# A change to a kernel

A Trainium2 kernel in raw Bass. Each change is traced through the code before it is run; then its result is given, and at the end why.

## The inputs

The reference program's inputs, by name, type and shape:

~~~text
L0_attn_x: float32 [16, 512, 256]
L0_attn_Wq: float32 [512, 256]
L0_attn_Wkv_down: float32 [64, 256]
L0_attn_Wk_up: float32 [512, 64]
L0_attn_Wv_up: float32 [512, 64]
L0_attn_Wo: float32 [256, 512]
L0_ffn_w_gate: float32 [704, 256]
L0_ffn_w_up: float32 [704, 256]
L0_ffn_w_down: float32 [256, 704]
~~~

## The kernel

This version passes the check below. Parts that the changes do not touch are left out, as marked.

~~~python
from contextlib import ExitStack
import concourse.bass as bass
from concourse import mybir
ALU = mybir.AluOpType
ACT = mybir.ActivationFunctionType
AX = mybir.AxisListType
F32 = mybir.dt.float32
F32R = mybir.dt.float32r
U32 = mybir.dt.uint32
BF16 = mybir.dt.bfloat16
P = 128
BLOCK = 16
EXPONENT = 0x7F800000
MAGIC = 1.5 * 2.0 ** 22
MAGIC_SQUARE = (2.0 ** 22 / 6) ** 0.5
MAGIC_LEAST = 2.0 ** 24 / 3
LEAST_SCALE = 1e-12
SHRINK = 1.0 + 2.0 ** -22
LN_EPS = 1e-5
SCALE_STEPS = 4
ROUND_STEPS = 3
class At:
    def __init__(self, c, k=0, i=None):
        self.c, self.k, self.i = c, k, i
    def plus(self, d):
        return At(self.c + d, self.k, self.i)
    def over(self, n):
        return At(self.c // n, self.k // n, self.i)
    def times(self, n, d=0):
        return At(self.c * n + d, self.k * n, self.i)
    def value(self):
        return self.c if self.i is None else self.i * self.k + self.c
    def n(self, per=1, add=0):
        return self.times(per, add).value()
    def any(self, per=1, add=0):
        return self.i is not None or self.c * per + add > 0
    def within(self, n):
        return self.i is not None or 0 <= self.c < n
def transformer_layer(nc, x, Wq, Wkv_down, Wk_up, Wv_up, Wo, w_gate, w_up, w_down, out):
    B, T, D = x.shape
    R = Wkv_down.shape[0]
    HD = Wq.shape[0]
    DH = 64
    H = HD // DH
    I = w_gate.shape[0]
    PAIRS = H // 2
    QH = 4
    CH = T // P
    KD = D // P
    HALF = I // 2
    IB = [(a, min(P, HALF - a)) for a in range(0, HALF, P)]
    NB = len(IB)
    SLOTS = B * H
    assert R == DH == 64 and H == 2 * CH and T == 512 and KD == 2 and HALF % BLOCK == 0 and NB == 3
    assert B % 2 == 0 and B >= 6
    with ExitStack() as ctx:
        def sb(name, shape, dt=F32):
            return ctx.enter_context(nc.sbuf_tensor(name, shape, dt))
        def sem(name):
            return ctx.enter_context(nc.semaphore(name))
        x_in = sb("x_in", [P, 2, CH, D])
        acc = sb("acc", [P, 2, CH, D])
        xn = sb("xn", [P, 2, D])
        xq = sb("xq", [P, 2, D])
        xt_hi = sb("xt_hi", [P, 2, 2 * KD, T], F32R)
        xt_lo = sb("xt_lo", [P, 2, 2 * KD, T], F32R)
        lat = sb("lat", [P, 2, T], F32R)
        lat1 = sb("lat1", [R + 1, 2, T], F32R)
        lat_tok = sb("lat_tok", [P, 2, CH, R + 2])
        q_hi = sb("q_hi", [P, QH, T], F32R)
        q_lo = sb("q_lo", [R + 1, QH, T], F32R)
        qp_hi = sb("qp_hi", [P, T], F32R)
        qp_lo = sb("qp_lo", [P, T], F32R)
        with nc.sbuf_tensor("weights_in", [P, 3 * CH * T], F32) as stage:
            pflat = stage[:, :]
        probs = sb("probs", [P, 2, CH, T])
        on_hi = sb("on_hi", [P, PAIRS, T], F32R)
        wq_in = sb("wq_in", [P, CH, D])
        on = sb("on", [P, T])
        inv_b = sb("inv_b", [P, T])
        key_sum = sb("key_sum", [P, 2, T])
        on_lo = sb("on_lo", [P, PAIRS, T], F32R)
        hid = sb("hid", [P, 2, HALF])
        hq = sb("hq", [P, 2, NB * P])
        ht_hi = sb("ht_hi", [P, 4, NB, P], F32R)
        ht_lo = sb("ht_lo", [P, 4, NB, P], F32R)
        h_norm = sb("h_norm", [P, HALF])
        x_norm = sb("x_norm", [P, D])
        w_magic = sb("w_magic", [P, 2, HALF], BF16)
        h_magic = sb("h_magic", [P, HALF], BF16)
        x_magic = sb("x_magic", [P, D], BF16)
        NBH, NBX = HALF // BLOCK, D // BLOCK
        h_small = sb("h_small", [P, 2, 4, NBH])
        x_small = sb("x_small", [P, 2, 4, NBX])
        wgu_hi = sb("wgu_hi", [P, KD, 2 * I], F32R)
        wgu_lo = sb("wgu_lo", [P, KD, 2 * I], F32R)
        wd_hi = sb("wd_hi", [P, 2, NB, D], F32R)
        wd_lo = sb("wd_lo", [P, 2, NB, D], F32R)
        wqk_hi = sb("wqk_hi", [P, KD, H * R], F32R)
        wqk_lo = sb("wqk_lo", [P, KD, H * R], F32R)
        wov_hi = sb("wov_hi", [P, PAIRS, D], F32R)
        wov_lo = sb("wov_lo", [P, PAIRS, D], F32R)
        wl_hi = sb("wl_hi", [P, KD, P], F32R)
        wl_lo = sb("wl_lo", [P, KD, P], F32R)
        ident = sb("ident", [P, P])
        row_max = sb("row_max", [P, 2, CH])
        neg_max = sb("neg_max", [CH, 2, P], F32R)
        inv_den = sb("inv_den", [P, 2, T // R])
        stats = sb("stats", [P, 2, 6])
        mean_var = sb("mean_var", [P, 2, 2])
        rstd = sb("rstd", [P, 2, 2])
        minus_half = sb("minus_half", [P, 1])
        aflat = acc[:, :, :, :].rearrange("p a b c -> p (a b c)")
        NR = -(-I // P)
        gate_w = pflat[:, 0:NR * D].rearrange("p (n d) -> p n d", d=D)
        o1 = NR * D
        down_w = pflat[:, o1:o1 + KD * I].rearrange("p (n i) -> p n i", i=I)
        o1 += KD * I
        wk_bd = pflat[:, o1:o1 + PAIRS * P].rearrange("p (n r) -> p n r", r=P)
        o1 += PAIRS * P
        wv_bd = pflat[:, o1:o1 + PAIRS * P].rearrange("p (n r) -> p n r", r=P)
        up_w = aflat[:, 0:NR * D].rearrange("p (n d) -> p n d", d=D)
        latw = aflat[:, NR * D:NR * D + D]
        wq_w = wq_in[:, :, :]
        wo_w = x_in[:, 1, :, :].rearrange("p (n a) d -> p n (a d)", n=KD)
        o1 += PAIRS * P
        wo_t = pflat[:, o1:o1 + PAIRS * D].rearrange("p (n d) -> p n d", d=D)
        inv_rows = nc.dram_tensor("inv_rows", (2, 2, T), F32).ap()
        def psum(name):
            return ctx.enter_context(nc.psum_tensor(name, [P, 512], F32))
        mx = [psum("mx0"), psum("mx1")]
        st = [psum("st0"), psum("st1")]
        po = psum("po")
        m0, m1, m2 = psum("m0"), psum("m1"), psum("m2")
        x_loaded = [[sem(f"x_loaded{b}{c}") for c in range(CH)] for b in range(2)]
        w_loaded = sem("w_loaded")
        f_loaded = [sem(f"{w}_loaded") for w in ("gate", "up", "down")]
        ones_ready = sem("ones_ready")
        const_ready = sem("const_ready")
        zeroed = sem("zeroed")
        w_scales = sem("w_scales")
        w_norm_done = sem("w_norm_done")
        w_square = sem("w_square")
        w_magic_done = sem("w_magic_done")
        w_round = sem("w_round")
        w_grid = sem("w_grid")
        wq_done = sem("wq_done")
        w_psum = sem("w_psum")
        w_hi_done = sem("w_hi_done")
        w_lo_done = sem("w_lo_done")
        x_scales = sem("x_scales")
        x_norm_done = sem("x_norm_done")
        x_square = sem("x_square")
        x_magic_done = sem("x_magic_done")
        x_round = sem("x_round")
        x_grid = sem("x_grid")
        xq_done = sem("xq_done")
        stats_step = sem("stats_step")
        rstd_step = sem("rstd_step")
        xn_done = sem("xn_done")
        xt_psum = sem("xt_psum")
        xt_hi_done = sem("xt_hi_done")
        xt_lo_done = sem("xt_lo_done")
        lat_psum = sem("lat_psum")
        lat_hi_done = sem("lat_hi_done")
        lat_lo_done = sem("lat_lo_done")
        ltok_psum = sem("ltok_psum")
        ltok_part = sem("ltok_part")
        ltok_done = sem("ltok_done")
        q_psum = sem("q_psum")
        q_hi_done = sem("q_hi_done")
        q_lo_done = sem("q_lo_done")
        q_hi_placed = [sem(f"q_hi_placed{b}") for b in range(2)]
        q_lo_placed = [sem(f"q_lo_placed{b}") for b in range(2)]
        mx_psum = sem("mx_psum")
        mx_taken = sem("mx_taken")
        mt_psum = sem("mt_psum")
        neg_done = sem("neg_done")
        neg_placed = [sem(f"neg_placed{b}") for b in range(2)]
        st_psum = sem("st_psum")
        exp_done = sem("exp_done")
        pv_done = sem("pv_done")
        sum_step = sem("sum_step")
        den_psum = sem("den_psum")
        inv_done = sem("inv_done")
        inv_stored = sem("inv_stored")
        inv_spread = sem("inv_spread")
        on_done = sem("on_done")
        on_hi_done = sem("on_hi_done")
        on_lo_done = sem("on_lo_done")
        gate_psum = sem("gate_psum")
        up_psum = sem("up_psum")
        tanh_done = sem("tanh_done")
        silu_done = sem("silu_done")
        hid_done = sem("hid_done")
        h_scales = sem("h_scales")
        h_norm_done = sem("h_norm_done")
        h_square = sem("h_square")
        h_magic_done = sem("h_magic_done")
        h_round = sem("h_round")
        h_grid = sem("h_grid")
        hq_done = sem("hq_done")
        ht_psum = sem("ht_psum")
        ht_hi_done = sem("ht_hi_done")
        ht_lo_done = sem("ht_lo_done")
        down_psum = sem("down_psum")
        down_taken = sem("down_taken")
        res_loaded = [sem(f"res_loaded{c}") for c in range(CH)]
        wov_psum = sem("wov_psum")
        out_done = sem("out_done")
        out_stored = [[sem(f"out_stored{b}{j}") for j in range(2)] for b in range(2)]
        def next_chunk(t):
            n = t.plus(11).over(2)
            return n if t.c % 2 and n.within(B * CH) else None
        def norm_chunk(t):
            return next_chunk(t.plus(1))
        def q_pair(t):
            m = t.plus(3).over(2)
            return m if t.c % 2 and m.within(B * PAIRS) else None
        def lat_seq(t):
            s = t.over(H).plus(1)
            return s if t.c % H == 4 and s.within(B) else None
        def ltok_seq(t):
            s = t.over(H).plus(1)
            return s if t.c % H == 6 and s.within(B) else None
        def weighed_pair(t):
            m = t.plus(-2).over(2)
            return m if t.c % 2 == 0 and m.within(B * PAIRS) else None
        def scaled_pair(t):
            m = t.plus(-3).over(2)
            return m if t.c % 2 and m.within(B * PAIRS) else None
        def split_pair(t):
            return weighed_pair(t.plus(-2))
        def down_chunk(t):
            n = t.plus(-5).over(2)
            return n if t.c % 2 and n.within(B * CH) else None
        def wov_half(t):
            s = t.over(H).plus(-1)
            m = s.times(2, t.c % H - 2)
            return m if t.c % H in (2, 3) and m.within(B * 2) else None
        LEAD = [At(c) for c in range(-12, 0)]
        TAIL = [At(SLOTS + c) for c in range(6)]
        def lead_slots(slot):
            for t in LEAD:
                slot(t)
        def all_slots(eng, slot):
            for c in range(SLOTS):
                slot(At(c))
            for t in TAIL:
                slot(t)
        def early_jobs():
            yield ("lat", None, P, KD * P, wl_hi[:, :, :].rearrange("p k c -> p (k c)"),
                   wl_lo[:, :, :].rearrange("p k c -> p (k c)"), 1.0)
            for k in range(KD):
                yield ("qk", k, P, H * R, wqk_hi[:, k, :], wqk_lo[:, k, :], DH ** -0.5)
            for m in range(0, PAIRS, 2):
                yield ("wo_t", m, P, 2 * D, wo_t[:, m:m + 2, :].rearrange("p a d -> p (a d)"), None, 1.0)
            for m in range(0, PAIRS, 2):
                yield ("ov", m, P, 2 * D, wov_hi[:, m:m + 2, :].rearrange("p a d -> p (a d)"),
                       wov_lo[:, m:m + 2, :].rearrange("p a d -> p (a d)"), 1.0)
        def late_jobs():
            for w, off in ((gate_w, 0), (up_w, I)):
                for n in range(0, NR, 4):
                    for k in range(KD):
                        rows = min(4 * P, I - n * P)
                        a = off + n * P
                        yield ("gu", (w, k, n, rows), P, rows, wgu_hi[:, k, a:a + rows], wgu_lo[:, k, a:a + rows], 1.0)
            for j in range(2):
                for n, (a, w) in enumerate(IB):
                    yield ("down", (j * HALF + a, w), w, D, wd_hi[0:w, j, n, :], wd_lo[0:w, j, n, :], 0.5)
        spare = aflat[:, (NR + 1) * D:(NR + 1) * D + 8 * NBH].rearrange("p (r k b) -> p r k b", r=2, k=4)
        w_small = [h_small[:, 0, :, :], h_small[:, 1, :, :], spare[:, 0, :, :], spare[:, 1, :, :]]
        def w_set(n):
            return h_norm if n % 2 == 0 else on[:, :]
        EARLY = list(early_jobs())
        JOBS = EARLY + list(late_jobs())
        WBANKS = [st[0], st[1], po, m0]
        LOWS = [sum(job[5] is not None for job in JOBS[:n]) for n in range(len(JOBS) + 1)]
        def lead_work(t):
            i = t.c + len(LEAD)
            quants = (min(2 * i, len(WQUANT)), min(2 * i + 2, len(WQUANT)))
            last = [0] * 7 + [len(EARLY)] + [len(EARLY) + 8] * 2 + [len(JOBS)] * 2
            return range(*quants), range(last[i - 1] if i else 0, last[i])
        WQUANT = []
        for w in (gate_w, up_w):
            WQUANT += [(w[:, n, :], min(P, I - n * P), D) for n in range(NR)]
        for n in range(KD):
            WQUANT += [(down_w[:, n, j * HALF:(j + 1) * HALF], P, HALF) for j in range(2)]
        block = ctx.enter_context(nc.Block())
        @block.sync
        def _(sp):
            def load_x(s, c):
                if s.i is None and s.c == 1 and c == 0:
                    sp.wait_ge(w_psum, len(EARLY))
                if s.c >= 2:
                    sp.wait_ge(xn_done, s.plus(-2).n(CH, c + 1))
                sp.dma_start(x_in[:, s.c % 2, c, :], x[s.value(), c * P:(c + 1) * P, :]).then_inc(x_loaded[s.c % 2][c], 16)
            load_x(At(0), 0)
            full = (I // P) * P
            for n, (dst, src) in enumerate(((gate_w, w_gate), (up_w, w_up))):
                sp.dma_start(dst[:, 0:I // P, :], src[0:full, :].rearrange("(n p) d -> p n d", p=P)).then_inc(f_loaded[n], 16)
                sp.dma_start(dst[0:I - full, I // P, :], src[full:I, :]).then_inc(f_loaded[n], 16)
            for c in range(1, CH):
                load_x(At(0), c)
            sp.dma_start(wq_w, Wq.rearrange("(n p) d -> p n d", p=P)).then_inc(w_loaded, 16)
            sp.dma_start(wo_w, Wo.rearrange("(n p) e -> p n e", p=P)).then_inc(w_loaded, 16)
            for u in range(2):
                sp.dma_start(latw[u * R:(u + 1) * R, :], Wkv_down).then_inc(w_loaded, 16)
            sp.wait_ge(zeroed, 1)
            for u in range(2):
                for dst, src in ((wk_bd, Wk_up), (wv_bd, Wv_up)):
                    sp.dma_start(dst[u * DH:(u + 1) * DH, :, u * R:(u + 1) * R],
                                 src.rearrange("(n u p) r -> u p n r", u=2, p=DH)[u]).then_inc(w_loaded, 16)
            sp.dma_start(down_w, w_down.rearrange("(n p) i -> p n i", p=P)).then_inc(f_loaded[2], 16)
            def place_query(m, u):
                h = 2 * m.c % QH + u
                sp.wait_ge(q_hi_done, m.n(1, 1))
                if u and m.over(2).any():
                    sp.wait_ge(st_psum, m.n(2 * CH, -2 * CH))
                for v in range(2):
                    sp.dma_start(q_hi[v * R:(v + 1) * R, h, :].bitcast(F32), qp_hi[u * R:(u + 1) * R, :].bitcast(F32)).then_inc(q_hi_placed[u], 16)
                sp.wait_ge(q_lo_done, m.n(1, 1))
                sp.dma_start(q_lo[0:R, h, :].bitcast(F32), qp_lo[u * R:(u + 1) * R, :].bitcast(F32)).then_inc(q_lo_placed[u], 16)
            def slot(t):
                m = scaled_pair(t)
                if m is not None:
                    sp.wait_ge(inv_done, m.n(1, 1))
                    sp.dma_start(inv_rows[m.c % 2].rearrange("v (p j) -> (v p) j", p=R), inv_den[:, m.c % 2, :]).then_inc(inv_stored, 16)
                u = t.plus(1)
                if u.within(SLOTS):
                    sp.wait_ge(neg_done, u.n(1, 1))
                    sp.dma_start(q_lo[R:R + 1, u.c % QH, :].bitcast(F32), neg_max[:, u.c % 2, :].bitcast(F32)).then_inc(neg_placed[u.c % 2], 16)
                if m is not None:
                    sp.wait_ge(inv_stored, m.n(16, 16))
                    for v in range(2):
                        sp.dma_start(inv_b[v * R:(v + 1) * R, :],
                                     inv_rows[m.c % 2, v:v + 1, :].broadcast_to([R, T])).then_inc(inv_spread, 16)
                m = wov_half(t.plus(-1))
                if m is not None:
                    s, j = m.over(2), m.c % 2
                    if t.i is None:
                        sp.wait_ge(out_done, m.n(1, 1))
                    sp.dma_start(out[s.value(), j * 2 * P:(j + 1) * 2 * P, :].rearrange("(c p) d -> p c d", p=P),
                                 acc[:, s.c % 2, 2 * j:2 * j + 2, :]).then_inc(out_stored[s.c % 2][j], 16)
                m = q_pair(t)
                if m is not None:
                    place_query(m, 0)
                d = t.over(2)
                if t.c % 2 == 0 and d.within(B * CH):
                    s, c = d.over(CH), d.c % CH
                    if d.c == 0:
                        sp.wait_ge(w_psum, len(JOBS))
                        sp.wait_ge(wq_done, len(WQUANT))
                    if s.c >= 2:
                        sp.wait_ge(out_stored[s.c % 2][c // 2], s.over(2).n(16))
                    sp.dma_start(acc[:, s.c % 2, c, :], x[s.value(), c * P:(c + 1) * P, :]).then_inc(res_loaded[c], 16)
                n = t.plus(17).over(2)
                if t.c % 2 and CH <= n.c < B * CH:
                    load_x(n.over(CH), n.c % CH)
                if m is not None:
                    place_query(m, 1)
            lead_slots(slot)
            all_slots(sp, slot)
            for b in range(2):
                for j in range(2):
                    sp.wait_ge(out_stored[b][j], 16 * B // 2)
        @block.gpsimd
        def _(pool):
            pool.memset(pflat[:, NR * D + KD * I:NR * D + KD * I + 2 * PAIRS * P], 0.0).then_inc(zeroed, 1)
            pool.memset(ident[:, :], 0.0).then_inc(const_ready, 1)
            pool.memset(minus_half[:, :], -0.5).then_inc(const_ready, 1)
            pool.wait_ge(const_ready, 2)
            pool.affine_select(out=ident[:, :], in_=ident[:, :], compare_op=ALU.not_equal, fill=1.0,
                               base=0, pattern=[[-1, P]], channel_multiplier=1).then_inc(const_ready, 1)
            def blocks(ap):
                return ap.rearrange("p (b e) -> p b e", e=BLOCK)
            def times_blocks(dst, src, per_block):
                rows, cols = src.shape
                return pool.tensor_tensor(blocks(dst), blocks(src),
                                          per_block.unsqueeze(2).broadcast_to([rows, cols // BLOCK, BLOCK]), ALU.mult)
            def weight_norm(q):
                w, rows, cols = WQUANT[q]
                if q >= 2:
                    pool.wait_ge(wq_done, q - 1)
                pool.wait_ge(w_scales, SCALE_STEPS * (q + 1))
                times_blocks(w_set(q)[0:rows, 0:cols], w[0:rows, :], w_small[q % 4][0:rows, 3, 0:cols // BLOCK]).then_inc(w_norm_done, 1)
            def weights(t, half):
                for q in lead_work(t)[0][half:half + 1]:
                    w, rows, cols = WQUANT[q]
                    if q == 0:
                        weight_norm(0)
                    if q + 1 < len(WQUANT):
                        weight_norm(q + 1)
                    ratio = w_set(q)[0:rows, 0:cols]
                    pool.wait_ge(w_round, q + 1)
                    pool.tensor_tensor(ratio, ratio, w_magic[0:rows, q % 2, 0:cols], ALU.subtract).then_inc(w_grid, 1)
                    pool.wait_ge(w_grid, q + 1)
                    times_blocks(w[0:rows, :], ratio, w_small[q % 4][0:rows, 1, 0:cols // BLOCK]).then_inc(wq_done, 1)
            def add_keys(t, kc):
                total, last = key_sum[:, t.c % 2, :], probs[:, t.c % 2, kc, :]
                pool.wait_ge(exp_done, t.n(CH, kc + 1))
                if kc == 1:
                    if t.over(2).any():
                        pool.wait_ge(den_psum, t.over(2).n())
                    first = probs[:, t.c % 2, 0, :]
                else:
                    pool.wait_ge(sum_step, t.n(CH - 1, kc - 1))
                    first = total
                pool.tensor_tensor(total, first, last, ALU.add).then_inc(sum_step, 1)
            def slot(t):
                w = t.plus(-1)
                if w.within(SLOTS):
                    add_keys(w, 3)
                m = split_pair(t)
                if m is not None:
                    pool.wait_ge(on_hi_done, m.n(1, 1))
                    pool.tensor_tensor(on_lo[:, m.c % PAIRS, :], on[:, :], on_hi[:, m.c % PAIRS, :].bitcast(F32),
                                       ALU.subtract).then_inc(on_lo_done, 1)
                if w.within(SLOTS):
                    pool.wait_ge(h_magic_done, w.n(1, 1))
                    if w.any(1, -1):
                        pool.wait_ge(ht_psum, w.n(1, -1))
                    pool.tensor_tensor(h_norm[:, :], h_norm[:, :], h_magic[:, :], ALU.add).then_inc(h_round, 1)
                    pool.wait_ge(h_round, w.n(1, 1))
                    pool.tensor_tensor(h_norm[:, :], h_norm[:, :], h_magic[:, :], ALU.subtract).then_inc(h_grid, 1)
                    pool.wait_ge(h_grid, w.n(1, 1))
                    times_blocks(hq[:, w.c % 2, 0:HALF], h_norm[:, :], h_small[:, w.c % 2, 1, :]).then_inc(hq_done, 1)
                n = norm_chunk(w)
                if n is not None:
                    pool.wait_ge(x_magic_done, n.n(1, 1))
                    if n.any(1, -1):
                        pool.wait_ge(xt_psum, n.n(1, -1))
                    pool.tensor_tensor(x_norm[:, :], x_norm[:, :], x_magic[:, :], ALU.add).then_inc(x_round, 1)
                    pool.wait_ge(x_round, n.n(1, 1))
                    pool.tensor_tensor(x_norm[:, :], x_norm[:, :], x_magic[:, :], ALU.subtract).then_inc(x_grid, 1)
                    pool.wait_ge(x_grid, n.n(1, 1))
                    times_blocks(xq[:, n.c % 2, :], x_norm[:, :], x_small[:, n.c % 2, 1, :]).then_inc(xq_done, 1)
                n = norm_chunk(t)
                if n is not None:
                    pool.wait_ge(stats_step, n.n(4, 4))
                    pool.tensor_tensor(rstd[:, n.c % 2, 1:2], rstd[:, n.c % 2, 0:1], minus_half[:, :],
                                       ALU.pow).then_inc(rstd_step, 1)
                if t.i is None and t.c < 0:
                    weights(t, 0)
                if t.within(SLOTS):
                    if t.any():
                        pool.wait_ge(hq_done, t.n())
                    pool.wait_ge(h_scales, t.n(SCALE_STEPS, SCALE_STEPS))
                    times_blocks(h_norm[:, :], hid[:, t.c % 2, :], h_small[:, t.c % 2, 3, :]).then_inc(h_norm_done, 1)
                if n is not None:
                    if n.any():
                        pool.wait_ge(xq_done, n.n())
                    pool.wait_ge(x_scales, n.n(SCALE_STEPS, SCALE_STEPS))
                    times_blocks(x_norm[:, :], xn[:, n.c % 2, :], x_small[:, n.c % 2, 3, :]).then_inc(x_norm_done, 1)
                if t.i is None and t.c < 0:
                    weights(t, 1)
                if t.within(SLOTS):
                    add_keys(t, 1)
                    add_keys(t, 2)
            lead_slots(slot)
            all_slots(pool, slot)
        @block.scalar
        def _(act):
            def jobs(numbers):
                for n in numbers:
                    _, _, rows, cols, hi, _, factor = JOBS[n]
                    act.wait_ge(w_psum, n + 1)
                    act.activation(hi, WBANKS[n % 4][0:rows, 0:cols], ACT.Copy, scale=factor).then_inc(w_hi_done, 1)
            def weights(t, half):
                for q in lead_work(t)[0][half:half + 1]:
                    w, rows, cols = WQUANT[q]
                    square = hid[0:rows, q % 2, 0:cols]
                    act.wait_ge(w_norm_done, q + 1)
                    act.activation(square, w_set(q)[0:rows, 0:cols], ACT.Square, scale=MAGIC_SQUARE).then_inc(w_square, 1)
                    act.wait_ge(w_square, q + 1)
                    if q >= 2:
                        act.wait_ge(w_grid, q - 1)
                    act.activation(w_magic[0:rows, q % 2, 0:cols], square, ACT.Copy, bias=MAGIC_LEAST).then_inc(w_magic_done, 1)
            def slot(t):
                def exp(kc):
                    if t.within(SLOTS):
                        act.wait_ge(st_psum, t.n(CH, kc + 1))
                        if t.over(2).any(CH, kc + 1 - CH):
                            act.wait_ge(pv_done, t.over(2).n(CH, kc + 1 - CH))
                        if kc == 0 and t.any(CH - 1, 1 - CH):
                            act.wait_ge(sum_step, t.n(CH - 1, 1 - CH))
                        act.activation(probs[:, t.c % 2, kc, :], st[kc % 2][:, :], ACT.Exp).then_inc(exp_done, 1)
                if t.within(SLOTS):
                    act.wait_ge(gate_psum, t.n(1, 1))
                    if t.any(1, -1):
                        act.wait_ge(h_norm_done, t.n(1, -1))
                    act.activation(hid[:, t.c % 2, :], m0[:, 0:HALF], ACT.Tanh, scale=0.5).then_inc(tanh_done, 1)
                u = t.plus(1)
                if u.within(SLOTS):
                    act.wait_ge(mt_psum, u.n(1, 1))
                    if u.over(2).any(16):
                        act.wait_ge(neg_placed[u.c % 2], u.over(2).n(16))
                    act.activation(neg_max[:, u.c % 2, :], m2[0:CH, NB * P:(NB + 1) * P], ACT.Copy, scale=-1.0).then_inc(neg_done, 1)
                u = t.plus(-2)
                if u.within(SLOTS):
                    act.wait_ge(ht_psum, u.n(1, 1))
                    act.activation(ht_hi[:, u.c % 4, :, :], m2[:, 0:NB * P].rearrange("p (k q) -> p k q", k=NB),
                                   ACT.Copy).then_inc(ht_hi_done, 1)
                w = t.plus(-1)
                if w.within(SLOTS):
                    act.wait_ge(h_norm_done, w.n(1, 1))
                    act.activation(hid[:, w.c % 2, :], h_norm[:, :], ACT.Square, scale=MAGIC_SQUARE).then_inc(h_square, 1)
                    act.wait_ge(h_square, w.n(1, 1))
                    act.activation(h_magic[:, :], hid[:, w.c % 2, :], ACT.Copy, bias=MAGIC_LEAST).then_inc(h_magic_done, 1)
                n = norm_chunk(w)
                if n is not None:
                    act.wait_ge(x_norm_done, n.n(1, 1))
                    act.activation(xq[:, n.c % 2, :], x_norm[:, :], ACT.Square, scale=MAGIC_SQUARE).then_inc(x_square, 1)
                    act.wait_ge(x_square, n.n(1, 1))
                    act.activation(x_magic[:, :], xq[:, n.c % 2, :], ACT.Copy, bias=MAGIC_LEAST).then_inc(x_magic_done, 1)
                m = split_pair(t)
                if m is not None:
                    act.wait_ge(on_done, m.n(1, 1))
                    if m.over(PAIRS).any(2):
                        act.wait_ge(wov_psum, m.over(PAIRS).n(2))
                    act.activation(on_hi[:, m.c % PAIRS, :], on[:, :], ACT.Copy).then_inc(on_hi_done, 1)
                exp(0)
                exp(1)
                m = q_pair(t)
                if m is not None:
                    act.wait_ge(q_psum, m.n(1, 1))
                    if m.any(1, -1):
                        for u in range(2):
                            act.wait_ge(q_hi_placed[u], m.n(2 * 16))
                    act.activation(qp_hi[:, :], m1[:, :], ACT.Copy).then_inc(q_hi_done, 1)
                exp(2)
                exp(3)
                s = lat_seq(t)
                if s is not None:
                    act.wait_ge(lat_psum, s.n(1, 1))
                    act.activation(lat[:, s.c % 2, :], m1[:, :], ACT.Copy).then_inc(lat_hi_done, 1)
                    act.activation(lat1[0:R, s.c % 2, :], m1[0:R, :], ACT.Copy).then_inc(lat_hi_done, 1)
                n = next_chunk(t)
                if n is not None:
                    c, b = n.c % CH, n.over(CH).c % 2
                    act.wait_ge(xt_psum, n.n(1, 1))
                    act.activation(xt_hi[:, b, :, c * P:(c + 1) * P], m2[:, :].rearrange("p (k q) -> p k q", k=2 * KD),
                                   ACT.Copy).then_inc(xt_hi_done, 1)
                s = ltok_seq(t)
                if s is not None:
                    act.wait_ge(ltok_psum, s.n(1, 1))
                    act.activation(lat_tok[:, s.c % 2, :, 0:R], m1[:, :].rearrange("p (c r) -> p c r", c=CH)[:, :, 0:R],
                                   ACT.Copy).then_inc(ltok_part, 1)
            for t in LEAD:
                weights(t, 0)
                jobs(lead_work(t)[1])
                slot(t)
                weights(t, 1)
            all_slots(act, slot)
        @block.vector
        def _(dve):
            def scales(src, small, step, done):
                rows, cols = src.shape
                b = src.rearrange("p (b e) -> p b e", e=BLOCK)
                least = 2 * LEAST_SCALE if step is h_scales else LEAST_SCALE
                dve.tensor_reduce(small[:, 0, :], b, AX.X, ALU.max, apply_absolute_value=True).then_inc(step, 1)
                dve.wait_ge(step, done.n(SCALE_STEPS, 1))
                dve.tensor_scalar(small[:, 2, :], small[:, 0, :], SHRINK / 6.0, SHRINK * least, ALU.mult, ALU.max).then_inc(step, 1)
                dve.tensor_scalar(small[:, 1, :], small[:, 0, :], 1.0 / 6.0, least, ALU.mult, ALU.max).then_inc(step, 1)
                dve.wait_ge(step, done.n(SCALE_STEPS, 2))
                dve.reciprocal(small[:, 3, :], small[:, 2, :]).then_inc(step, 1)
            def to_grid(a, e, step, done):
                dve.tensor_scalar(e.bitcast(U32), a.bitcast(U32), EXPONENT, None, ALU.bitwise_and).then_inc(step, 1)
                dve.wait_ge(step, done.n(ROUND_STEPS, 1))
                dve.tensor_scalar(e, e, 1.0, MAGIC, ALU.max, ALU.mult).then_inc(step, 1)
                dve.wait_ge(step, done.n(ROUND_STEPS, 2))
                dve.tensor_tensor(a, a, e, ALU.add).then_inc(step, 1)
            def jobs(numbers):
                for n in numbers:
                    _, _, rows, cols, hi, lo, factor = JOBS[n]
                    if lo is not None:
                        dve.wait_ge(w_hi_done, n + 1)
                        dve.scalar_tensor_tensor(lo, WBANKS[n % 4][0:rows, 0:cols], factor, hi.bitcast(F32),
                                                 ALU.mult, ALU.subtract).then_inc(w_lo_done, 1)
            def max_rows(t, qc):
                u = t.plus(2)
                if u.within(SLOTS):
                    dve.wait_ge(mx_psum, u.n(CH, qc + 1))
                    dve.tensor_reduce(row_max[:, u.c % 2, qc:qc + 1], mx[qc % 2][:, :], AX.X, ALU.max).then_inc(mx_taken, 1)
            def weight_scales(q):
                w, rows, cols = WQUANT[q]
                if q in (0, NR, 2 * NR):
                    dve.wait_ge(f_loaded[q // NR], 16 * (2 if q < 2 * NR else 1))
                if q >= 4:
                    dve.wait_ge(wq_done, q - 3)
                scales(w[0:rows, :], w_small[q % 4][0:rows, :, 0:cols // BLOCK], w_scales, At(q))
            def weights(t, half):
                for q in lead_work(t)[0][half:half + 1]:
                    w, rows, cols = WQUANT[q]
                    for a in range(q + 2 if q else 0, min(q + 3, len(WQUANT))):
                        weight_scales(a)
                    ratio = w_set(q)[0:rows, 0:cols]
                    dve.wait_ge(w_magic_done, q + 1)
                    dve.tensor_tensor(ratio, ratio, w_magic[0:rows, q % 2, 0:cols], ALU.add).then_inc(w_round, 1)
            def slot(t):
                n = norm_chunk(t)
                if n is not None:
                    s, c, b = n.over(CH), n.c % CH, n.c % 2
                    chunk = x_in[:, s.c % 2, c, :]
                    dve.wait_ge(x_loaded[s.c % 2][c], s.over(2).n(16, 16))
                    dve.bn_stats(stats[:, b, :], chunk).then_inc(stats_step, 1)
# ... lines 607 to 610 left out
                    dve.tensor_tensor(rstd[:, b, 0:1], mean_var[:, b, 1:2], rstd[:, b, 0:1], ALU.add).then_inc(stats_step, 1)
                if t.i is None and t.c < 0:
                    weights(t, 0)
                max_rows(t, 0)
# ... lines 615 to 673 left out
                if s is not None:
                    dve.wait_ge(lat_hi_done, s.n(2, 1))
                    low = lat[R:P, s.c % 2, :]
                    dve.tensor_tensor(low, m1[R:P, :], low.bitcast(F32), ALU.subtract).then_inc(lat_lo_done, 1)
                if t.i is None and t.c < 0:
                    weights(t, 1)
                m = next_chunk(t)
                if m is not None:
                    c, v = m.c % CH, m.over(CH).c % 2
                    dve.wait_ge(xt_hi_done, m.n(1, 1))
                    dve.tensor_tensor(xt_lo[:, v, :, c * P:(c + 1) * P], m2[:, :].rearrange("p (k q) -> p k q", k=2 * KD),
                                      xt_hi[:, v, :, c * P:(c + 1) * P].bitcast(F32), ALU.subtract).then_inc(xt_lo_done, 1)
                m = wov_half(t)
# ... lines 687 to 702 left out
            dve.memset(wd_lo[:, :, NB - 1, :].bitcast(F32), 0.0).then_inc(ones_ready, 1)
            for t in LEAD:
                js = lead_work(t)[1]
                jobs(js)
# ... lines 707 to 709 left out
        def _(pe):
            def limbs(dst, terms):
                ms = [m for lh, ll, rh, rl in terms for m in ((lh, rh), (lh, rl), (ll, rh))]
                for n, (a, b) in enumerate(ms):
                    last = pe.matmul(dst, a, b, start=(n == 0), stop=(n == len(ms) - 1))
                return last
            QUANTS = {}
            for n, job in enumerate(JOBS):
# ... lines 718 to 720 left out
                elif job[0] == "down":
                    QUANTS[n] = len(WQUANT)
            def jobs(numbers):
                for n in numbers:
# ... lines 725 to 739 left out
                    elif kind == "down":
                        a, w = index
                        for k in range(KD):
                            last = pe.transpose(bank[0:w, k * P:(k + 1) * P], down_w[:, k, a:a + w], ident[:, :])
                    elif kind == "lat":
                        for k in range(KD):
                            last = pe.transpose(bank[:, k * P:(k + 1) * P], latw[:, k * P:(k + 1) * P], ident[:, :])
                    elif kind == "qk":
# ... lines 748 to 750 left out
                    elif kind == "wo_t":
                        for m in range(2):
                            for k in range(KD):
                                last = pe.transpose(bank[:, m * D + k * P:m * D + (k + 1) * P],
                                                    wo_w[:, k, (index + m) * P:(index + m + 1) * P], ident[:, :])
                    else:
                        pe.wait_ge(w_hi_done, n - 1)
                        for m in range(2):
                            last = pe.matmul(bank[:, m * D:(m + 1) * D], wv_bd[:, index + m, :], wo_t[:, index + m, :],
                                             start=True, stop=True)
                    last.then_inc(w_psum, 1)
            def m0_free(t):
                if wov_half(t) is not None:
                    pe.wait_ge(out_done, wov_half(t).n(1, 1))
                elif down_chunk(t) is not None:
                    pe.wait_ge(down_taken, down_chunk(t).n(1, 1))
                elif t.within(SLOTS):
                    pe.wait_ge(silu_done, t.n(1, 1))
            def m1_free(t):
                if q_pair(t) is not None:
                    pe.wait_ge(q_lo_done, q_pair(t).n(1, 1))
                elif ltok_seq(t) is not None:
                    pe.wait_ge(ltok_done, ltok_seq(t).n(1, 1))
                elif lat_seq(t) is not None:
                    pe.wait_ge(lat_hi_done, lat_seq(t).n(2, 2))
                    pe.wait_ge(lat_lo_done, lat_seq(t).n(1, 1))
                elif t.within(SLOTS):
                    pe.wait_ge(hid_done, t.n(1, 1))
            def turned_taken(t):
                if t.plus(1).within(SLOTS):
                    pe.wait_ge(neg_done, t.n(1, 2))
                if t.plus(-2).within(SLOTS):
                    pe.wait_ge(ht_lo_done, t.n(1, -1))
            def m2_free(t):
                if next_chunk(t) is not None:
                    pe.wait_ge(xt_lo_done, next_chunk(t).n(1, 1))
                elif weighed_pair(t) is not None:
                    pe.wait_ge(inv_done, weighed_pair(t).n(1, 1))
                else:
                    turned_taken(t)
            def query_scores(t, qc):
                u = t.plus(2)
                if u.within(SLOTS):
                    s, m = u.over(H), u.over(2)
                    if qc == 0:
                        pe.wait_ge(q_hi_placed[u.c % 2], m.n(2 * 16, 2 * 16))
                        pe.wait_ge(lat_hi_done, s.n(2, 2))
                        pe.wait_ge(lat_lo_done, s.n(1, 1))
                    if u.any(CH, qc - 1):
                        pe.wait_ge(mx_taken, u.n(CH, qc - 1))
                    pe.matmul(mx[qc % 2][:, :], q_hi[:, u.c % QH, qc * P:(qc + 1) * P], lat[:, s.c % 2, :],
                              start=True, stop=True).then_inc(mx_psum, 1)
            def turn(t):
                u, w = t.plus(-2), t.plus(1)
                if u.within(SLOTS) or w.within(SLOTS):
                    m2_free(t.plus(-1))
                if u.within(SLOTS):
                    pe.wait_ge(hq_done, u.n(1, 1))
                    for k in range(NB):
                        last = pe.transpose(m2[:, k * P:(k + 1) * P], hq[:, u.c % 2, k * P:(k + 1) * P], ident[:, :])
                    last.then_inc(ht_psum, 1)
                if w.within(SLOTS):
                    pe.wait_ge(mx_taken, w.n(CH, CH))
                    pe.transpose(m2[0:CH, NB * P:(NB + 1) * P], row_max[:, w.c % 2, :], ident[:, :]).then_inc(mt_psum, 1)
            def key_scores(t, kc):
                if t.within(SLOTS):
                    s, h = t.over(H), t.c % QH
                    if kc == 0:
                        pe.wait_ge(q_lo_placed[t.c % 2], t.over(2).n(16, 16))
                        pe.wait_ge(neg_placed[t.c % 2], t.over(2).n(16, 16))
                    if t.any(CH, kc - 1):
                        pe.wait_ge(exp_done, t.n(CH, kc - 1))
                    keys = slice(kc * P, (kc + 1) * P)
                    pe.matmul(st[kc % 2][:, :], lat[:, s.c % 2, keys], q_hi[:, h, :], start=True, stop=False)
                    pe.matmul(st[kc % 2][:, :], lat1[:, s.c % 2, keys], q_lo[:, h, :], start=False, stop=True).then_inc(st_psum, 1)
            def into_hidden(t, dst, first, done):
                s, c, j = t.over(H), t.c % H // 2, t.c % 2
                b, tok, cols = s.c % 2, slice(c * P, (c + 1) * P), slice(first + j * HALF, first + (j + 1) * HALF)
                limbs(dst[:, 0:HALF], [(xt_hi[:, b, KD + k, tok], xt_lo[:, b, KD + k, tok], wgu_hi[:, k, cols],
                                        wgu_lo[:, k, cols]) for k in range(KD)]).then_inc(done, 1)
            def gate(t):
                if t.within(SLOTS):
                    m0_free(t.plus(-1))
                    into_hidden(t, m0, 0, gate_psum)
            def up(t):
                if t.within(SLOTS):
                    m1_free(t.plus(-1))
                    into_hidden(t, m1, I, up_psum)
# ... lines 839 to 851 left out
            def weights_sum(t):
                m = weighed_pair(t)
                if m is not None:
# ... lines 855 to 860 left out
                    for j in range(T // R):
                        for v in range(2):
                            last = pe.matmul(m2[v * R:(v + 1) * R, j:j + 1],
                                             key_sum[:, v, :].rearrange("p (q j) -> p q j", j=T // R)[:, :, j],
                                             lat_tok[:, s.c % 2, 0, R:R + 1], start=True, stop=True)
                    last.then_inc(den_psum, 1)
            def slot(t):
# ... lines 868 to 886 left out
                if m is not None:
                    b, cols = m.over(PAIRS).c % 2, slice(m.c % PAIRS * P, (m.c % PAIRS + 1) * P)
                    limbs(m1[:, :], [(wqk_hi[:, k, cols], wqk_lo[:, k, cols], xt_hi[:, b, k, :], xt_lo[:, b, k, :])
                                     for k in range(KD)]).then_inc(q_psum, 1)
                d = down_chunk(t)
                if d is not None:
# ... lines 893 to 912 left out
                if s is not None:
                    b = s.c % 2
                    pe.wait_ge(xt_lo_done, s.n(CH, CH))
                    limbs(m1[:, :], [(wl_hi[:, k, :], wl_lo[:, k, :], xt_hi[:, b, k, :], xt_lo[:, b, k, :])
                                     for k in range(KD)]).then_inc(lat_psum, 1)
                s = ltok_seq(t)
                if s is not None:
# ... lines 920 to 922 left out
                    last.then_inc(ltok_psum, 1)
                n = next_chunk(t)
                if n is not None:
                    if t.plus(-2).within(SLOTS) or t.plus(1).within(SLOTS):
# ... lines 927 to 930 left out
                if n is not None:
                    pe.wait_ge(xn_done, n.n(1, 1))
                    pe.wait_ge(xq_done, n.n(1, 1))
                    for v, src in enumerate((xn, xq)):
                        for k in range(KD):
                            last = pe.transpose(m2[:, (v * KD + k) * P:(v * KD + k + 1) * P],
                                                src[:, n.c % 2, k * P:(k + 1) * P], ident[:, :])
                    last.then_inc(xt_psum, 1)
# ... lines 939 to 954 left out
            pe.wait_ge(const_ready, 3)
            for t in LEAD:
                jobs(lead_work(t)[1])
                if t.c == -4:
                    pe.wait_ge(ones_ready, 5)
                slot(t)
            pe.wait_ge(w_hi_done, len(JOBS))
            pe.wait_ge(w_lo_done, LOWS[-1])
            all_slots(pe, slot)
_INS = ['L0_attn_x', 'L0_attn_Wq', 'L0_attn_Wkv_down', 'L0_attn_Wk_up', 'L0_attn_Wv_up', 'L0_attn_Wo',
        'L0_ffn_w_gate', 'L0_ffn_w_up', 'L0_ffn_w_down']
def kernel(**inputs):
# ... lines 967 to 972 left out
    for name in _INS:
        a = _np.ascontiguousarray(inputs[name])
        arrays[f"in_{name}_dram"] = a
        args.append(nc.dram_tensor(f"in_{name}_dram", a.shape, _mybir.dt.from_np(a.dtype), kind="ExternalInput").ap())
    shape = inputs['L0_attn_x'].shape
    out = nc.dram_tensor("out_dram", shape, _mybir.dt.float32, kind="ExternalOutput").ap()
    transformer_layer(nc, *args, out)
    return _run(nc, [arrays], core_ids=[0]).results[0]["out_dram"]
~~~

## The check

Each version is built for the chip and then run in the instruction-level simulator with its race detector on. The run must end, and the outputs must be finite and agree with the reference within bounds. A version can fail by a data race, a semaphore race, a deadlock, NaN or inf, wrong values, a read of memory that it has not written, or a refusal by the build. The simulator fills memory that was never written with NaN and refuses most reads of bytes that still belong to an earlier tile.

## Change 1, to the kernel above

~~~diff
--- before.py
+++ after.py
@@ -122,7 +122,7 @@
         up_w = aflat[:, 0:NR * D].rearrange("p (n d) -> p n d", d=D)
         latw = aflat[:, NR * D:NR * D + D]
         wq_w = wq_in[:, :, :]
-        wo_w = x_in[:, 1, :, :].rearrange("p (n a) d -> p n (a d)", n=KD)
+        wo_w = key_sum[:, :, :]
         o1 += PAIRS * P
         wo_t = pflat[:, o1:o1 + PAIRS * D].rearrange("p (n d) -> p n d", d=D)
         inv_rows = nc.dram_tensor("inv_rows", (2, 2, T), F32).ap()
@@ -213,7 +213,7 @@
             n = t.plus(11).over(2)
             return n if t.c % 2 and n.within(B * CH) else None
         def norm_chunk(t):
-            return next_chunk(t.plus(1))
+            return next_chunk(t.plus(3))
         def q_pair(t):
             m = t.plus(3).over(2)
             return m if t.c % 2 and m.within(B * PAIRS) else None
@@ -238,7 +238,7 @@
             s = t.over(H).plus(-1)
             m = s.times(2, t.c % H - 2)
             return m if t.c % H in (2, 3) and m.within(B * 2) else None
-        LEAD = [At(c) for c in range(-12, 0)]
+        LEAD = [At(c) for c in range(-14, 0)]
         TAIL = [At(SLOTS + c) for c in range(6)]
         def lead_slots(slot):
             for t in LEAD:
@@ -277,7 +277,9 @@
         WBANKS = [st[0], st[1], po, m0]
         LOWS = [sum(job[5] is not None for job in JOBS[:n]) for n in range(len(JOBS) + 1)]
         def lead_work(t):
-            i = t.c + len(LEAD)
+            i = t.c + 12
+            if i < 0:
+                return range(0), range(0)
             quants = (min(2 * i, len(WQUANT)), min(2 * i + 2, len(WQUANT)))
             last = [0] * 7 + [len(EARLY)] + [len(EARLY) + 8] * 2 + [len(JOBS)] * 2
             return range(*quants), range(last[i - 1] if i else 0, last[i])
@@ -290,8 +292,6 @@
         @block.sync
         def _(sp):
             def load_x(s, c):
-                if s.i is None and s.c == 1 and c == 0:
-                    sp.wait_ge(w_psum, len(EARLY))
                 if s.c >= 2:
                     sp.wait_ge(xn_done, s.plus(-2).n(CH, c + 1))
                 sp.dma_start(x_in[:, s.c % 2, c, :], x[s.value(), c * P:(c + 1) * P, :]).then_inc(x_loaded[s.c % 2][c], 16)
@@ -354,7 +354,7 @@
                     if s.c >= 2:
                         sp.wait_ge(out_stored[s.c % 2][c // 2], s.over(2).n(16))
                     sp.dma_start(acc[:, s.c % 2, c, :], x[s.value(), c * P:(c + 1) * P, :]).then_inc(res_loaded[c], 16)
-                n = t.plus(17).over(2)
+                n = t.plus(19).over(2)
                 if t.c % 2 and CH <= n.c < B * CH:
                     load_x(n.over(CH), n.c % CH)
                 if m is not None:
~~~

### Trace

1. The diff, hunk by hunk.
 - `wo_w` moves from `x_in[:, 1]` to `key_sum[:, :, :]`. DMA writer, `w_loaded`, PE reader.
 - `norm_chunk(t)` becomes `next_chunk(t.plus(3))`. Touches x_in, stats, rstd, xn, x_norm, x_magic, x_small, xq and their semaphores.
 - `LEAD` starts at -14 instead of -12.
 - `lead_work` uses `i = t.c + 12`, with empty ranges for i < 0.
 - `load_x` loses the wait `w_psum >= len(EARLY)`.
 - The prefetch index becomes `t.plus(19).over(2)`.

2. Shape of `wo_w`. The asserts give CH = 4, H = 8, PAIRS = 4, KD = 2, T = 512, hence D = 256 and HD = 512. The old view of `x_in[:, 1]`, [128, 4, 256], was [128, 2, 512]; `key_sum` is [128, 2, 512] in F32. The DMA source `"(n p) e -> p n e"` is [128, 2, 512]. The PE slice `wo_w[:, k, (index + m) * P:...]` ends at 512. Dtype and shape agree, and no allocation changes.

3. Can Pool overwrite `key_sum` before the wo_t transposes have read it? Its first printed write is `add_keys(0, 1)`, behind `pool.wait_ge(exp_done, 2)`. Exp waits on `st_psum`, which PE increments at slot 0, after all `jobs`. The Trainium skill's tensor engine page states that MATMULs start and complete in program order, and a transpose is a MATMUL, so the reads are complete. The DMA itself finishes before the transposes through the `w_loaded` wait, whose line is left out of `jobs`; its counts are not altered by the move. The one printed reader, in `weights_sum`, belongs to the slots. The overwrite is ordered.

4. What did the removed wait protect? Only `wo_w` inside `x_in[:, 1]`. The weight views that remain lie in `pflat`, `aflat` (acc), `wq_in` and now `key_sum`. The first load into `x_in[:, 1]` is therefore into unused bytes. `acc` keeps its own guard, `w_psum >= len(JOBS)` and `wq_done`, at t = 0.

5. Lead slots. At t = -14 and -13, `lead_work` returns `range(0), range(0)`. The slice `[half:half + 1]` of an empty range is empty, and `jobs` loops zero times. At t = -12, i = 0 and at t = -1, i = 11, the last of the 12 entries of `last`. The weights schedule stays at the same t. Other helpers at the new slots: `lat_seq(-14)` needs t % 8 == 4, and -14 % 8 = 2; `wov_half(-14)` gives s = -3, so None; `q_pair(-13)` gives m = -5, None; `next_chunk(-13)` gives n = -1, None.

6. Which chunks are normalised? t must be even and n = (t + 14)/2: t = -14 gives 0, t = -12 gives 1, t = 0 gives 7, and the last, n = 4B - 1, falls at t = 8B - 16, inside the slots. The `norm_chunk(w)` stage is at t = 2n - 13, so -13 for chunk 0. `next_chunk` keeps chunk n at 2n - 11. Every chunk appears once, in order.

7. Loads. n = (t + 19)/2 at odd t: t = -11 gives chunk 4, t = -13 gives 3, excluded by `CH <= n.c`; chunks 0 to 3 come from the prologue. Chunk n loads at 2n - 19 and is first read by DVE at 2n - 14, the same distance as before. Chunk 8 loads at t = -3 behind `xn_done >= 1`, chunk 0 of slot -14. The count matches the bytes being replaced.

8. Two-deep `xn` now runs further ahead: chunk n is normalised at 2n - 14, and PE transposes chunk n - 2 at 2n - 15. Can `xn[:, b]` be overwritten early? The DVE line that writes xn is left out. DVE's own slot 2n - 15 contains `dve.wait_ge(xt_hi_done, m.n(1, 1))` for chunk n - 2, and ACT's xt_hi follows `xt_psum`. DVE has passed that wait before any instruction of slot 2n - 14. Chunk 2: slot -10, after the wait `xt_hi_done >= 1` in slot -11. The same wait protects `x_small[:, b]`, since chunk n - 2's `xt_psum` needed its `xq_done`. Two slots keep it.

9. `xq` is first overwritten by ACT's Square for chunk n, slot 2n - 13. ACT's own slot 2n - 15 ran `act.wait_ge(xt_psum, n.n(1, 1))` for chunk n - 2, so PE has finished that buffer. Pool's later write also has `pool.wait_ge(xt_psum, n - 1)`. Closed for both writers.

10. Single `x_norm` and `x_magic`. Pool writes x_norm for chunk n at 2n - 14 after `xq_done >= n`; chunk n - 1 finished with both at 2n - 15. ACT writes x_magic after `x_norm_done >= n + 1`, which follows that `xq_done`. `rstd` at slot -14 reads `minus_half`, made before `pool.wait_ge(const_ready, 2)`.

11. Is there a cycle through Pool's `xt_psum` wait, now on PE slot t - 2 rather than t - 4? Pool slot -13 and -11: n = 0, 1, no wait. Slot -9, chunk 2: needs xt_psum 1, PE slot -11, which needs xn_done 1 and xq_done 1 from slots -14 and -13. Slot -7, chunk 3: needs PE slot -9, whose use of m2 needs at most DVE's xt_lo of slot -11; that DVE slot first runs weights(-11, 1), fed by Pool's slot -11, already issued. Slot -3, chunk 5: needs PE slot -5, after the EARLY jobs, whose loads and ACT/DVE halves do not depend on Pool slot -3 in the printed lines.

12. A middle trip, Pool slot 7, chunk 10: needs PE slot 5 to transpose chunk 8. PE slot 5's `turn` needs `hq_done` of u = 3, Pool slot 4. The printed exp and sum waits point to Pool slots at or before 5. No printed edge leads back to Pool slot 7. The middle of PE's slot is partly left out, but its parity and slot positions are unchanged.

13. SP without the early wait only runs sooner; its prefetch sits after `place_query(m, 0)`. For chunk 8 that waits on `q_hi_done` of slot -3, well before DVE needs the chunk at slot 2. SP forms no cycle there.

14. Weighing. Wo's new home is ordered by `exp_done`, and the freed x_in half has no other user. The riskiest new access is the earlier reuse of `xn` and `xq`, closed by `dve.wait_ge(xt_hi_done, m.n(1, 1))` and ACT's `xt_psum` wait in slot 2n - 15. No fault found; residual doubt lies in the omitted DVE and PE slot lines. Forecast: the version passes.

Verdict before the run: it passes the check (chance of passing: 88 in 100).

### Result

The version passed the check. It also gave the right result on a Trainium2 chip.

## Why change 1 passed

A near version deadlocked:

~~~text
DeadlockException: Deadlock detected!
simulate(): machine quiescent with 16 timeline(s) still parked — deadlock:
  Core 0: ACT waits for PL, PL waits for DVE, DVE waits for SP, SP waits for PE, PE waits for ACT.
  Core 0: ACT is stuck at I-5182 (Activatio
~~~

From that version to this one:

~~~diff
--- before.py
+++ after.py
@@ -123,5 +123,5 @@
         latw = aflat[:, NR * D:NR * D + D]
         wq_w = wq_in[:, :, :]
-        wo_w = x_in[:, 1, :, :].rearrange("p (n a) d -> p n (a d)", n=KD)
+        wo_w = key_sum[:, :, :]
         o1 += PAIRS * P
         wo_t = pflat[:, o1:o1 + PAIRS * D].rearrange("p (n d) -> p n d", d=D)
@@ -293,6 +293,4 @@
         def _(sp):
             def load_x(s, c):
-                if s.i is None and s.c == 1 and c == 0:
-                    sp.wait_ge(w_psum, len(EARLY))
                 if s.c >= 2:
                     sp.wait_ge(xn_done, s.plus(-2).n(CH, c + 1))
~~~

Moving normalisation two slots earlier makes DVE meet chunk 4 at t = -6 (2·4 - 14), where it waits on `x_loaded[1][0]`; before the change it was t = -4. The EARLY jobs stay at t = -5, since `last` gives len(EARLY) first at i = 7. In the near version SP, at t = -11, still ran `sp.wait_ge(w_psum, len(EARLY))` before loading chunk 4. DVE slot -6 then needed a load that needed PE's jobs of slot -5.

The message's ring fits the code. DVE waits for SP at chunk 4. SP waits for PE on `w_psum`. PE waits for ACT, likely on `w_hi_done`, as in `pe.wait_ge(w_hi_done, n - 1)`. ACT waits for PL, likely on `w_norm_done` in `weights(-6, 1)`; PL waits for DVE, likely on `stats_step` for chunk 4. The message, cut short, names only ACT's instruction, I-5182, by a number that the printed code does not resolve.

The line that keeps this version right is `wo_w = key_sum[:, :, :]`, which makes the wait removable: Wo no longer lies in `x_in[:, 1]`. Its new bytes are first overwritten by `add_keys(0, 1)`, behind `exp_done` >= 2, hence behind PE's slot 0, after all transposes. The rule, from the code and the message: an in-order queue must not wait on work that follows its own blocked consumer. The original was safe because slot -4 follows slot -5.

The trace in hindsight. The forecast was right. Steps 3 and 4 decided it: Wo's new bytes are ordered by `exp_done`, and the removed wait guarded only the old ones. The trace never noticed that the removal is needed: with the wait kept, DVE slot -6 would precede the EARLY jobs of slot -5. Its step 11 passes from Pool slot -7 to -3 without treating chunk 4.

Step 3 is false in "The one printed reader, in `weights_sum`": `add_keys` also reads `key_sum` through `first = total` for kc 2 and 3, after its own first write, so the order holds.

Steps 8 and 12 leaned on partly left-out DVE and PE lines. The pass settles the doubt about a cycle or race there for the simulator, and the chip run gave the right result.

To carry over. When a pipeline stage is moved earlier in a prologue, recompute the slot at which its first loads are needed and compare it with the slot of the work that every wait on the loading queue names; here slot -6 against slot -5.
